# Choice of the toep2 slot for the last group's second-convolution filters on the tensor engine

A Trainium2 kernel in raw Bass, reviewed for correctness before it was run.

## The reference

~~~python
import numpy as np
import jax
import jax.numpy as jnp
def _softmax(x, axis=-1):
    return jax.nn.softmax(x, axis=axis)
def _gelu(x):
    return jax.nn.gelu(x, approximate=True)
def _silu(x):
    return jax.nn.silu(x)
def _sigmoid(x):
    return jax.nn.sigmoid(x)
def _layernorm(x, axis=-1, eps=1e-05):
    m = jnp.mean(x, axis=axis, keepdims=True)
    v = jnp.var(x, axis=axis, keepdims=True)
    return (x - m) / jnp.sqrt(v + eps)
def _scatter_add(tgt, idx, src, axis=0):
    return tgt.at[idx].add(src)
def _segment_sum(src, seg, n):
    return jax.ops.segment_sum(src, seg, n)
kernel_name = 'mk_conv_preact_d2_conv_nchw384_r2_940166'
def setup_inputs(seed: int=0):
    np.random.seed(seed)
    _w = jnp.asarray
    def _rec_inputs():
        import jax
        import jax.numpy as jnp
        _gk = jax.random.key(seed)
        x = -0.0001476 + 0.9999 * jax.random.normal(jax.random.fold_in(_gk, 1), (32, 192, 56, 56), jnp.float32)
        return x
    x = _rec_inputs()
    def _L0_conv_setup():
        import jax, jax.numpy as jnp
        import numpy as np
        DIM = 192
        KERNEL = 31
        PAD = KERNEL // 2
        key = jax.random.key(seed)
        k1, k2 = jax.random.split(key)
        x = jax.random.normal(k1, (32, DIM, 56, 56), dtype=jnp.float32)
        weight = jax.random.normal(k2, (DIM, 1, KERNEL, KERNEL), dtype=jnp.float32)
        bias_term = jnp.zeros((DIM,), dtype=jnp.float32)
        return {'x': x, 'weight': weight, 'bias_term': bias_term}
    _L0_conv_all = _L0_conv_setup()
    _L0_conv_in = {k: v for k, v in _L0_conv_all.items() if k in ('weight', 'bias_term')}
    del _L0_conv_all
    def _L1_conv_setup():
        import jax, jax.numpy as jnp
        import numpy as np
        from jax import lax
        PLANES = 192
        N_POINTS = 4
        KERNEL_SIZE = 11
        INIT_RADIUS = 2.0 * (2.0 / KERNEL_SIZE)
        def _make_kernels(weight_coord, radius, weights):
            K = KERNEL_SIZE
            lin = jnp.linspace(-1.0, 1.0, K)
            gy, gx = jnp.meshgrid(lin, lin, indexing='ij')
            kernel_coord = jnp.stack([gy, gx], axis=0).reshape(2, K * K)
            diff = weight_coord[:, :, None, :] - kernel_coord.T[None, None, :, :]
            diff = jnp.transpose(diff, (0, 1, 3, 2)).reshape(1, N_POINTS, 2, K, K)
            d = jax.nn.relu(1.0 - jnp.abs(diff).sum(axis=2) / radius)
            kernels = jnp.matmul(weights, d.reshape(1, N_POINTS, K * K)).reshape(PLANES, K, K)
            kernels = jnp.flip(jnp.transpose(kernels, (0, 2, 1)), axis=1)
            return kernels
        key = jax.random.key(seed)
        k1, k2, k3 = jax.random.split(key, 3)
        x = jax.random.normal(k1, (16, PLANES, 32, 32), dtype=jnp.float32)
        weight_coord = jnp.clip(0.2 * jax.random.normal(k2, (1, N_POINTS, 2), dtype=jnp.float32), -1.0, 1.0)
        radius = jnp.full((1, N_POINTS, 1, 1), INIT_RADIUS, dtype=jnp.float32)
        weights = 0.02 * jax.random.normal(k3, (1, PLANES, N_POINTS), dtype=jnp.float32)
        return {'x': x, 'weight_coord': weight_coord, 'radius': radius, 'weights': weights}
    _L1_conv_all = _L1_conv_setup()
    _L1_conv_in = {k: v for k, v in _L1_conv_all.items() if k in ('weight_coord', 'radius', 'weights')}
    del _L1_conv_all
    return {'x': x, 'L0_conv_weight': _L0_conv_in['weight'], 'L0_conv_bias_term': _L0_conv_in['bias_term'], 'L1_conv_weight_coord': _L1_conv_in['weight_coord'], 'L1_conv_radius': _L1_conv_in['radius'], 'L1_conv_weights': _L1_conv_in['weights']}
def reference(x, L0_conv_weight, L0_conv_bias_term, L1_conv_weight_coord, L1_conv_radius, L1_conv_weights):
    import jax
    import jax.numpy as jnp
    def _L0_conv_ref(x, weight, bias_term):
        import jax, jax.numpy as jnp
        import numpy as np
        DIM = 192
        KERNEL = 31
        PAD = KERNEL // 2
        out = jax.lax.conv_general_dilated(x, weight, window_strides=(1, 1), padding=[(PAD, PAD), (PAD, PAD)], dimension_numbers=('NCHW', 'OIHW', 'NCHW'), feature_group_count=DIM)
        return out + bias_term[None, :, None, None]
    def _L1_conv_ref(x, weight_coord, radius, weights):
        import jax, jax.numpy as jnp
        import numpy as np
        from jax import lax
        PLANES = 192
        N_POINTS = 4
        KERNEL_SIZE = 11
        INIT_RADIUS = 2.0 * (2.0 / KERNEL_SIZE)
        def _make_kernels(weight_coord, radius, weights):
            K = KERNEL_SIZE
            lin = jnp.linspace(-1.0, 1.0, K)
            gy, gx = jnp.meshgrid(lin, lin, indexing='ij')
            kernel_coord = jnp.stack([gy, gx], axis=0).reshape(2, K * K)
            diff = weight_coord[:, :, None, :] - kernel_coord.T[None, None, :, :]
            diff = jnp.transpose(diff, (0, 1, 3, 2)).reshape(1, N_POINTS, 2, K, K)
            d = jax.nn.relu(1.0 - jnp.abs(diff).sum(axis=2) / radius)
            kernels = jnp.matmul(weights, d.reshape(1, N_POINTS, K * K)).reshape(PLANES, K, K)
            kernels = jnp.flip(jnp.transpose(kernels, (0, 2, 1)), axis=1)
            return kernels
        kernels = _make_kernels(weight_coord, radius, weights)
        pad = KERNEL_SIZE // 2
        out = lax.conv_general_dilated(x, kernels[:, None, :, :], window_strides=(1, 1), padding=[(pad, pad), (pad, pad)], dimension_numbers=('NCHW', 'OIHW', 'NCHW'), feature_group_count=PLANES)
        return out
    def _gn(v, G=32, eps=1e-05):
        B_, C_, H_, W_ = v.shape
        g = v.reshape(B_, G, C_ // G, H_, W_)
        m = jnp.mean(g, axis=(2, 3, 4), keepdims=True)
        s = jnp.var(g, axis=(2, 3, 4), keepdims=True)
        return ((g - m) / jnp.sqrt(s + eps)).reshape(v.shape)
    def _ln_c(v, eps=1e-06):
        m = jnp.mean(v, axis=1, keepdims=True)
        s = jnp.var(v, axis=1, keepdims=True)
        return (v - m) / jnp.sqrt(s + eps)
    def _ln_t(v, eps=1e-05):
        m = jnp.mean(v, axis=-1, keepdims=True)
        s = jnp.var(v, axis=-1, keepdims=True)
        return (v - m) / jnp.sqrt(s + eps)
    def _to_tokens(v):
        B_, C_, H_, W_ = v.shape
        return v.reshape(B_, C_, H_ * W_).transpose(0, 2, 1)
    def _from_tokens(t, like):
        B_, C_, H_, W_ = like.shape
        return t.transpose(0, 2, 1).reshape(B_, C_, H_, W_)
    x = x + _L0_conv_ref(_gn(x), L0_conv_weight, L0_conv_bias_term)
    x = x + _L1_conv_ref(_gn(x), L1_conv_weight_coord, L1_conv_radius, L1_conv_weights)
    return x
_drawn_inputs = setup_inputs
def setup_inputs(seed=0):
    import zlib
    import numpy as np
    out = dict(_drawn_inputs(seed))
    spreads = {'L0_conv_bias_term': (0.0, 2.0), 'L1_conv_radius': (0.3636363744735718, 0.6)}
    factors = {'L1_conv_weight_coord': 43.915, 'L1_conv_weights': 30.854}
    for name, (base, spread) in spreads.items():
        noise = np.random.default_rng([zlib.crc32(name.encode()), seed]).standard_normal(out[name].shape)
        drawn = base * np.exp(spread * noise) if base else spread * noise
        out[name] = jnp.asarray(drawn.astype(out[name].dtype))
    for name, factor in factors.items():
        out[name] = (out[name] * factor).astype(out[name].dtype)
    return out
~~~

## The kernel before

This version failed with a data race:

~~~text
RaceCondition: Single-core race (core 0)
READ(toep2) without proper synchronization with prior op WRITE(toep2) that updates toep2_landed1 to 11920, but this READ only waited on toep2_landed1 >= 11904. The prior op is SDMA packets on HWDGE queue of SP (qSPDynamicHW) engines 0,1,2,3,4,5,6,7,8,9,10,11,12,13,14,15 (#3451 on engine 0).
Prior Instruction I-1158 :  SP DMACopy wait:S[conv_done]>=378 out=[dt.float32@toep2_set+2016:[[8064, 16], [224, 9], [1, 84]]] in=[dt.float32@padded2_set+378500:[[4, 16], [104, 9], [1, 84]]] queue=qSPDynamicHW mode=Copy oob_is_err=True cce_op=AluOpType.bypass single_packet=False ant_dge_precooked=False  update:S[toep2_landed1]+=16
Current Instruction I-5991 :  PE Matmult wait:S[toep2_landed0]>=12032 out=[dt.float32@acc_set+2048:[[4096, 112], [1, 448]]] in=[dt.float32r@x_hi_set+3456:[[4896, 128], [1, 448]], dt.float32r@toep2_set+3584:[[4032, 128], [2, 112]]] start_tensor_calc=True stop_tensor_calc=False tile_size=(128, 128) tile_position=(0, 0) 
~~~

Parts that the change does not touch are left out, as marked.

~~~python
from contextlib import ExitStack
import concourse.bass as bass
from concourse import mybir
ALU = mybir.AluOpType
ACT = mybir.ActivationFunctionType
AX_X = mybir.AxisListType.X
F32 = mybir.dt.float32
F32R = mybir.dt.float32r
P = 128
B, C, H, W = 32, 192, 56, 56
GROUPS = 32
CG = C // GROUPS
BANDS = 4
HB = 16
HB_LAST = H - (BANDS - 1) * HB
RUN = HB * W
HALF = RUN // 2
HALVES = H * W // HALF
M = 2 * H
JW = W // 2
N = JW * B
BANK = 512
JH = JW // 2
WP = W + 4
JE = JH + 1
N_D = JE * B
JQ = JH // 2
JZ = JQ + 1
N_HALVED = 3 * JZ
N_OP = {1: (2 * JE + N_HALVED) * B, 2: 3 * N_D}
AT_EVEN = 0
AT_D = JE + 1
AT_D2 = AT_D + 2 * JE
AT_MEMBERS = AT_D2 + 2 * JZ
AT_ODD = AT_MEMBERS + JZ + 1
N_T = AT_ODD + JE + 1
CP = 96
CT = C // CP
K1, K2 = 31, 11
POINTS = 4
EPS = 1e-5
X_RING = 4
P_RING = 2
T_RING = 2
I_RING = 1
AHEAD = 2
FIRST, SECOND = 1, 2
F_PLACES = 2
PLACES = [0, N_OP[1], 2 * N_OP[1]]
N_PLACES = 2 * N_OP[1] + N_OP[2]
PATTERN = [x for c in range(CG) for x in ((FIRST, c), (SECOND, (c - 2) % CG))]
SLOTS = len(PATTERN)
FIRST_SLOTS = [s for s in range(SLOTS) if PATTERN[s][0] == FIRST]
SECOND_SLOTS = [s for s in range(SLOTS) if PATTERN[s][0] == SECOND]
LATE_SLOTS = [s for s in SECOND_SLOTS if PATTERN[s][1] >= CG - 2]
NORM_STEPS = 15
# ... lines 57 to 101 left out
def slots(i):
    if not isinstance(i, int) or 2 <= i < GROUPS:
        return list(range(SLOTS))
    return [s for s in range(SLOTS) if 0 <= channel(i, s)[1] < GROUPS]
# ... lines 106 to 108 left out
def job(i, s):
    if isinstance(i, int) and not 2 <= i < GROUPS:
        return sum(len(slots(k)) for k in range(i)) + slots(i).index(s)
    return i * SLOTS + (s + CG - 2 - SLOTS)
def ring(i, s, size):
    return job(i if isinstance(i, int) else 2, s) % size
def first_ordinal(i, s):
    return i * CG + PATTERN[s][1]
LAST_SHORT = 8
def last_place(i, s):
    if not isinstance(i, int) or i < GROUPS or channel(i, s)[1] != GROUPS - 1:
        return None
    return {0: 0, 1: 1, 2: 2, 5: 0}.get(PATTERN[s][1])
def place(i, s):
    if isinstance(i, int) and i >= GROUPS:
        return PLACES[(job(i, s) - (GROUPS * SLOTS - LAST_SHORT)) % 3]
    return PLACES[PATTERN[s][1] % F_PLACES] if PATTERN[s][0] == FIRST else PLACES[F_PLACES]
def place_free(i, s):
    if isinstance(i, int) and i >= GROUPS:
        return job(i, s) - 2
    conv, n = PATTERN[s][0], job(i, s)
    if conv == FIRST:
        if isinstance(i, int) and i < 2:
            firsts = [(a, b) for a in range(2) for b in slots(a) if PATTERN[b][0] == FIRST]
            at = firsts.index((i, s)) - F_PLACES
# ... lines 134 to 146 left out
def earlier(i, s):
    here = slots(i)
    if s != here[0]:
        return i, here[here.index(s) - 1]
    if isinstance(i, int) and i == 0:
        return None
    return i - 1, slots(i - 1)[-1]
MEASURED = {0: [0, 1], 1: [2], 4: [3], 6: [4, 5]}
MEASURED_SECOND_GROUP = {6: [0, 1, 2], 8: [3, 4, 5]}
NORM1_SLOT = 8
LAST_FIRST = FIRST_SLOTS[-1]
def on_gpsimd(i):
    return not isinstance(i, int) or i >= 2
def norm2_group(i, s):
    if not isinstance(i, int):
        return i - 1 if s == 2 else None
    if i == 1:
# ... lines 164 to 167 left out
def norm_ordinal(conv, g):
    if conv == FIRST:
        return 0 if isinstance(g, int) and g == 0 else g * 2 - 1
    return norm2_ordinal(g)
def norm2_ordinal(i):
    return 2 * GROUPS - 1 if isinstance(i, int) and i == GROUPS - 1 else i * 2 + 2
def positive(value):
    return not isinstance(value, int) or value > 0
def conv_norm_kernel(nc, x, weight1, bias, coord, radius, weight2, out):
    f1, f2 = Filter(K1, -1), Filter(K2, 0)
    with ExitStack() as ctx:
        def sb(name, shape, dt=F32):
            return ctx.enter_context(nc.sbuf_tensor(name, shape, dt))
        def sem(name):
            return ctx.enter_context(nc.semaphore(name))
# ... lines 183 to 189 left out
        gathered = yt[0:B, JH * B:JH * B + HALVES * CG * 6]
        toep1 = sb("toep1", [P, T_RING, f1.block], F32R)
        toep2 = sb("toep2", [P, T_RING, f2.block], F32R)
        bias_all = sb("bias_all", [P, C])
        part1 = sb("part1", [P, 2, CG, 6])
# ... lines 195 to 203 left out
        acc = ctx.enter_context(nc.psum_tensor("acc", [P, P_RING, 4, BANK], F32))
        padded1 = nc.dram_tensor("padded1", [C, 2, f1.padded], F32)
        padded2 = nc.dram_tensor("padded2", [C, 2, f2.padded], F32)
# ... lines 207 to 211 left out
        params_landed = sem("params_landed")
        toep1_landed = [sem(f"toep1_landed{k}") for k in range(T_RING)]
        toep2_landed = [sem(f"toep2_landed{k}") for k in range(T_RING)]
        bufs_zeroed = sem("bufs_zeroed")
        area2_zeroed = sem("area2_zeroed")
# ... lines 217 to 256 left out
        AREAS = [[0, f1.padded],
                 [W1_FIRST + K1 * K1 + k * f2.padded for k in range(4)],
                 [2 * CG * RUN, 2 * CG * RUN]]
        WORK_START = [W1_FIRST + K1 * K1, AREAS[1][3] + f2.padded, CG * RUN]
        WORKS = [2, 2, 1]
# ... lines 262 to 267 left out
        TEMPS = WORK_START[0] + 2 * f1.K * 2 * (f1.D + f1.sums)
# ... lines 269 to 278 left out
        STAGES = [[(f1, 0, 0), (f1, 0, 1)],
                  [(f2, 0, 0), (f2, 0, 1), (f2, 1, 0), (f2, 1, 1)],
                  [(f1, 1, 0), (f1, 1, 1)]]
        BEFORE = [0, 2, 6, 8]
# ... lines 283 to 320 left out
        BUFS_ZEROED = 3 + 2 * I_RING + sum(len(margins(0, u)) + len(untapped(0, u)) for u in range(len(STAGES[0])))
# ... lines 322 to 375 left out
        def _(sp):
            def load_x(g):
                for q in range(BANDS):
                    sp.dma_start(raw_band(g, q, 0, CG), dram_band(x_dram, g, q, 0, CG)).then_inc(x_landed, 16)
            def load_toeplitz(m, place, f, padded, toep, landed):
                for q in range(BANDS):
                    (lo, hi), rows = f.windows[q], band_rows(q)
                    first = HB - rows
                    for e in range(2):
                        src = bass.AP(padded, m * (2 * f.padded) + e * f.padded + (lo - HB * q + f.pad + first) * f.cell,
                                      [[f.cell, rows], [f.period, f.L], [1, (hi - lo) * f.cell]])
                        slabs = toep[2 * (HB * q + first) + e:2 * HB * (q + 1):2, place, :].rearrange(
                            "p (k n) -> p k n", n=f.slab)
                        sp.dma_start(slabs[:, :, lo * f.cell:hi * f.cell].bitcast(F32), src).then_inc(landed[place], 16)
# ... lines 390 to 426 left out
            sp.wait_ge(toep_zeroed, 1)
            for m in range(T_RING):
                load_toeplitz1(m, m)
            store_filters(0, CG, CP // 2)
            def filters_and_first_loads(k):
# ... lines 432 to 439 left out
                if k == 4:
                    filters_stored()
                    sp.wait_ge(toep_zeroed, 2)
                    for m in range(T_RING):
                        load_toeplitz2(m, m)
                if k == 5:
# ... lines 446 to 453 left out
            def next_toeplitz(i, s):
                conv, g, c = channel(i, s)
                m = g * CG + (c + T_RING)
                if not isinstance(m, int) or m < C:
                    (load_toeplitz1 if conv == FIRST else load_toeplitz2)(m, c % T_RING)
            def last_filters(n):
                at = n - (GROUPS * SLOTS - LAST_SHORT)
# ... lines 461 to 467 left out
            def iteration(i):
                for s in slots(i):
                    n = job(i, s)
                    if positive(n):
                        sp.wait_ge(conv_done, n)
                        if isinstance(i, int) and i >= GROUPS and s != slots(GROUPS)[0]:
                            last_filters(n)
                        else:
                            next_toeplitz(*earlier(i, s))
                        if isinstance(i, int) and i == GROUPS - 1 and s == SLOTS - 1:
                            sp.wait_ge(idle_cleared, 3)
                            load_last(0)
                        if isinstance(i, int) and i == GROUPS and s == slots(i)[0]:
                            load_last(1)
                    if isinstance(i, int) and i < 2:
                        filters_and_first_loads(n)
                    if s == 5 and not (isinstance(i, int) and i < 2):
                        sp.wait_ge(residual_added, job(i, 3) + 1)
                        store(i - 2, CG // 2, CG)
                    if s == 7 and not (isinstance(i, int) and (i == 0 or i + 2 >= GROUPS)):
                        if positive(i - 1):
                            sp.wait_ge(out_stored, (i - 1) * (16 * BANDS * 2))
                        sp.wait_ge(x_landed, (i + 1) * (16 * BANDS))
                        if isinstance(i, int) and i == 1:
                            filters_stored()
                        load_x(i + 2)
# ... lines 494 to 604 left out
        def _(act):
# ... lines 606 to 710 left out
            def iteration(i):
                peeled = isinstance(i, int)
                for s in slots(i):
                    after, then = later(i, s, AHEAD), later(i, s, AHEAD + 1)
# ... lines 715 to 747 left out
        def _(dve):
# ... lines 749 to 852 left out
            def statistics2(i, s, halves=(0, 1)):
                if halves[0] == 0:
                    dve.wait_ge(residual_added, job(i, s) + 1)
                    nc.vector.memset(wait_carrier[:], 0.0)
                conv, g, c = channel(i, s)
                statistics(part2, parts2_ready, g, c, halves)
            for u in range(len(STAGES[0])):
                for part in margins(0, u):
                    nc.vector.memset(part, 0.0).then_inc(bufs_zeroed, 1)
                for part in untapped(0, u):
                    nc.vector.memset(part, 0.0).then_inc(bufs_zeroed, 1)
            for at in (AT_EVEN, AT_ODD - 1, AT_ODD + JE):
                nc.vector.memset(xt[:, at * B:(at + 1) * B], 0.0).then_inc(bufs_zeroed, 1)
            for k in range(I_RING):
                nc.vector.memset(image(k)[:, :, 0:1], 0.0).then_inc(bufs_zeroed, 1)
                nc.vector.memset(image(k)[:, :, 1 + W:], 0.0).then_inc(bufs_zeroed, 1)
            dve.wait_ge(bufs_zeroed, BUFS_ZEROED)
            nc.vector.memset(acc[B * (BANDS - 1):P], 0.0).then_inc(acc_zeroed, 1)
            def sum_taps(u):
                dve.wait_ge(taps_laid, 2 * (u + 1))
                pair = work(0, u).rearrange("p k o (m s) -> p k o s m", s=2)
                for o in range(2):
                    nc.vector.tensor_tensor(work_sums(0, u)[:, :, o, 0:f1.D // 2], pair[:, :, o, 0, :], pair[:, :, o, 1, :],
                                            ALU.add).then_inc(sums_ready, 1)
                dve.wait_ge(sums_ready, sums_done(0, u) - 1)
                add_halved(0, u, nc.vector).then_inc(sums_ready, 1)
            def low_taps(u):
                dve.wait_ge(w_hi_ready, 2 * u + 1)
                nc.vector.tensor_tensor(padded_rows(0, u, 1).bitcast(F32R)[:, :, :, 0:f1.D], work(0, u),
                                        padded_rows(0, u, 0)[:, :, :, 0:f1.D], ALU.subtract).then_inc(w_lo_ready, 1)
            def low_sums(u):
                dve.wait_ge(w_hi_ready, 2 * u + 2)
                dve.wait_ge(sums_ready, sums_done(0, u))
                nc.vector.tensor_tensor(padded_rows(0, u, 1).bitcast(F32R)[:, :, :, f1.D:f1.L], work_sums(0, u),
                                        padded_rows(0, u, 0)[:, :, :, f1.D:f1.L], ALU.subtract).then_inc(w_lo_ready, 1)
            def first_statistics(k):
                dve.wait_ge(x0_landed[k], 16 * BANDS)
                for c in (2 * k, 2 * k + 1):
                    statistics(part1, parts1_ready, 0, c)
            sum_taps(0)
            dve.wait_ge(params_landed, 16 * 3)
            nc.vector.reciprocal(radius_inverse[:], radius_all[:]).then_inc(radius_inverted, 1)
            sum_taps(1)
            low_taps(0)
            low_sums(0)
            low_taps(1)
            low_sums(1)
            for k in range(CG // 2):
                first_statistics(k)
            normalisation(0, 0, part1, parts1_ready, norm1, 0)
            for s in slots(0)[:AHEAD]:
                transpose_in(0, s)
                differences(0, s)
                low_inner(0, s)
                low(0, s)
            def iteration(i):
                peeled = isinstance(i, int)
                for s in slots(i):
                    conv, g, c = channel(i, s)
                    n = job(i, s)
                    after, before = later(i, s, AHEAD), earlier(i, s)
                    measure_next = not (peeled and (i == 0 or i >= GROUPS - 1))
                    measured = (MEASURED_SECOND_GROUP if peeled and i == 1 else MEASURED) if measure_next else {}
                    group2 = norm2_group(i, s)
                    after_norm2 = s == 4 and len(slots(i)) == SLOTS
                    early2 = s == 2 and group2 is not None
                    early1 = s == NORM1_SLOT and measure_next and len(slots(i)) == SLOTS
                    measure_before = (before is not None and PATTERN[before[1]][0] == FIRST
                                      and not (before[1] == 0 and len(slots(i)) == SLOTS))
                    def second_normalisation():
                        if group2 is not None:
                            normalised = None if peeled and i == 1 else later(i, s, AHEAD if s == SLOTS - 1 else 1)
                            normalised = normalised and job(*normalised) + 1
                            if early2:
                                return normalised
                            else:
                                normalisation(norm2_ordinal(group2), group2, part2, parts2_ready, norm2, n, normalised)
                    if early2:
                        normalisation_begins(norm2_ordinal(group2), group2, part2, parts2_ready, n)
                    if early1:
                        normalisation_begins(i * 2 + 1, i + 1, part1, parts1_ready, n)
                    if after:
                        transpose_in(*after)
                    if conv == FIRST:
                        if after and not on_gpsimd(after[0]):
                            differences(*after)
                        if measure_before:
                            statistics2(*before)
                        normalised = second_normalisation()
                        if after_norm2:
                            statistics2(i, 0)
                        if s in measured and s == min(measured):
                            dve.wait_ge(x_landed, (i + 1) * (16 * BANDS))
                        for c1 in measured.get(s, []):
                            statistics(part1, parts1_ready, i + 1, c1)
                        if not early1 and s == NORM1_SLOT and measure_next:
                            normalisation(i * 2 + 1, i + 1, part1, parts1_ready, norm1, n, job(i, LAST_FIRST) + 1)
                        combine(i, s)
                        low_first = after and not on_gpsimd(after[0])
                        if low_first:
                            low_inner(*after)
                            low(*after)
                        outputs(i, s)
                        transpose_out(i, s)
                        if after and not low_first:
                            low_inner(*after)
                        if not low_first:
                            add_residual(i, s)
                        if early2:
                            normalisation_ends(norm2_ordinal(group2), norm2, normalised)
                        if early1:
                            normalisation_ends(i * 2 + 1, norm1, job(i, LAST_FIRST) + 1)
                        if after and not low_first:
                            low(*after)
                        if low_first:
                            add_residual(i, s)
                    else:
                        if measure_before:
                            statistics2(*before, (0,))
                        if after and not on_gpsimd(after[0]):
                            differences(*after)
                        if group2 is not None:
                            statistics2(*before, (1,))
                            second_normalisation()
                        for c1 in measured.get(s, []):
                            statistics(part1, parts1_ready, i + 1, c1, (0,))
                        outputs(i, s)
                        if measure_before and group2 is None:
                            statistics2(*before, (1,))
                        for c1 in measured.get(s, []):
                            statistics(part1, parts1_ready, i + 1, c1, (1,))
                        transpose_out(i, s)
                        low_first = after and not on_gpsimd(after[0])
                        if low_first:
                            low_inner(*after)
                            low(*after)
                        add_residual(i, s)
                        if after and not low_first:
                            low_inner(*after)
                            low(*after)
                    if peeled and i == 0 and n == CG - 1 - AHEAD:
                        dve.wait_ge(last_band_zeroed, 2)
                        dve.wait_ge(x_landed, 16 * BANDS)
                        for c1 in range(CG):
                            statistics(part1, parts1_ready, 1, c1)
                        normalisation(1, 1, part1, parts1_ready, norm1, n + 1, job(0, LAST_FIRST) + 1)
            iteration(0)
            iteration(1)
            with dve.Fori(2, GROUPS - 1) as i:
                iteration(i)
            for k in range(GROUPS - 1, GROUPS + 2):
                iteration(k)
        @block.tensor
        def _(pe):
            pe.wait_ge(acc_zeroed, 1)
            def toeplitz(toep, f, place, part, k):
                return bass.AP(toep, place * f.block + k * f.slab + part, [[T_RING * f.block, P], [2, M]])
            def last_toeplitz(block, part, k):
                return bass.AP(toep1, block * f2.block + k * f2.slab + part, [[T_RING * f1.block, P], [2, M]])
            def convolve(i, s, f, toep, place_of_toep):
                n, at, p = job(i, s), place(i, s), ring(i, s, P_RING)
                done = [p2_done, None, u_done, None, conv_done] if f.halved else [p2_done, None, conv_done]
                before_outer = 3 if f.halved else 1
                for k, (bank, column, start, shift, held, count, matrices) in enumerate(f.products()):
                    if k == before_outer:
                        pe.wait_ge(lo_ready, n + 1)
                        if positive(n + 1 - P_RING):
                            pe.wait_ge(image_ready, n + 1 - P_RING)
                    def outputs(m):
                        return max(0, -(m + shift)), min(count, held - (m + shift))
                    matrices = sorted(matrices, key=lambda x: outputs(x[0])[0] - outputs(x[0])[1])
                    for m, w in matrices:
                        j0, j1 = outputs(m)
                        dst = acc[0:M, p, bank, (column + j0) * B:(column + j1) * B]
                        cols = slice(at + (start + j0 + m + shift) * B, at + (start + j1 + m + shift) * B)
                        for part, src in ((0, x_hi), (0, x_lo), (1, x_hi)):
                            block = last_place(i, s)
                            stationary = (toeplitz(toep, f, place_of_toep, part, w) if block is None
                                          else last_toeplitz(block, part, w))
                            last = nc.tensor.matmul(dst, stationary, src[:, cols],
                                                    start=(m == matrices[0][0] and part == 0 and src is x_hi),
                                                    stop=(m == matrices[-1][0] and part == 1), skip_group_check=True)
                    if done[k] is not None:
                        last.then_inc(done[k], 1)
            def iteration(i):
                for s in slots(i):
                    n = job(i, s)
                    pe.wait_ge(lo_inner_ready, n + 1)
                    if positive(n + 1 - P_RING):
                        pe.wait_ge(y_ready, n + 1 - P_RING)
                    conv, g, c = channel(i, s)
                    f, toep, landed = (f1, toep1, toep1_landed) if conv == FIRST else (f2, toep2, toep2_landed)
                    block = last_place(i, s)
                    if block is not None:
                        pe.wait_ge(last_landed[block], 16 * 2 * BANDS * (2 if c == 5 else 1))
                    elif isinstance(i, int) and i >= GROUPS and g == GROUPS - 1:
                        pe.wait_ge(landed[c - 3], (g * CG // T_RING + 1) * (16 * 2 * BANDS))
                    else:
                        pe.wait_ge(landed[c % T_RING],
                                   g * (16 * 2 * BANDS * CG // T_RING) + 16 * 2 * BANDS * (c // T_RING + 1))
                    convolve(i, s, f, toep, c % T_RING)
            iteration(0)
            iteration(1)
            with pe.Fori(2, GROUPS) as i:
                iteration(i)
            iteration(GROUPS)
            iteration(GROUPS + 1)
_INS = ["x", "L0_conv_weight", "L0_conv_bias_term", "L1_conv_weight_coord", "L1_conv_radius", "L1_conv_weights"]
def kernel(**inputs):
    import numpy as _np
    import concourse.bacc as _bacc
    from concourse.bass_utils import run_bass_kernel_spmd as _run
    nc = _bacc.Bacc("TRN2", target_bir_lowering=False, num_devices=1)
    arrays, args = {}, []
    for name in _INS:
        a = _np.ascontiguousarray(inputs[name])
        arrays[f"in_{name}_dram"] = a
        args.append(nc.dram_tensor(f"in_{name}_dram", a.shape, mybir.dt.from_np(a.dtype), kind="ExternalInput").ap())
    out = nc.dram_tensor("out_0_dram", (B, C, H, W), F32, kind="ExternalOutput").ap()
    conv_norm_kernel(nc, *args, out)
    r = _run(nc, [arrays], core_ids=[0])
    return r.results[0]["out_0_dram"]
~~~

## The change

In the tail, channels 0, 1, 2 and 5 of the last group take their second-convolution Toeplitz blocks from idle `toep1` space, while channels 3 and 4 stay in `toep2`. They are loaded early, each into the slot that frees first, so their slot parity is the reverse of the usual `c % T_RING`. The change makes the matmuls read the slot whose landing semaphore they already wait on, which should remove the reported race and leave every other job as it was.

~~~diff
--- before.py
+++ after.py
@@ -1049,9 +1049,10 @@
                         pe.wait_ge(landed[c - 3], (g * CG // T_RING + 1) * (16 * 2 * BANDS))
                     else:
                         pe.wait_ge(landed[c % T_RING],
                                    g * (16 * 2 * BANDS * CG // T_RING) + 16 * 2 * BANDS * (c // T_RING + 1))
-                    convolve(i, s, f, toep, c % T_RING)
+                    swapped = isinstance(i, int) and i >= GROUPS and g == GROUPS - 1
+                    convolve(i, s, f, toep, (c + 1) % T_RING if swapped else c % T_RING)
             iteration(0)
             iteration(1)
             with pe.Fori(2, GROUPS) as i:
                 iteration(i)
~~~

## The check

The check is the build for the chip, then a run in the instruction-level simulator with its race detector on. The run must end, and the outputs must be finite and agree with the reference within bounds. The ways it can end:

A. it passes
B. a data race: two accesses to the same memory (SBUF, PSUM or DRAM) that nothing orders, a PSUM bank conflict among them
C. a semaphore race: a wait that different increments can meet, or an increment or clear that is not ordered with a wait and can change what the wait sees
D. deadlock or hang: instructions wait on each other for ever, whether the build finds the cycle, the simulator stops, or the run times out
E. NaN or inf turns up in an output or on the way
F. wrong values: finite, but they differ from the reference by more than the check allows
G. a read of memory that was never written or still holds another tile's data, or an access out of bounds
H. the build refuses the kernel: no space, an operand or instruction that the hardware rules do not allow, or a check of the builder such as low-precision accumulation
I. the chip stops the program with an error

## The review, before the run

**What the edit reaches.** `swapped` needs an integer `i >= GROUPS` and `g == 31`. Those are jobs 378–383: c = 0, 1, 2, 3 in iteration 32 and c = 4, 5 in iteration 33. `last_place` sends c = 0, 1, 2, 5 to `last_toeplitz`, which ignores `place_of_toep`. Only c = 3 (job 381) and c = 4 (job 382) change, to slots 0 and 1.

**Does this match the loads?** The race message decodes cleanly.
- `f2.block` is 4032/2 = 2016, so destination +2016 is slot 1.
- Source offset 378500 = 190·2·996 + 20, so m = 190, which is c = 4. It is issued after `conv_done >= 378`, when job 377 (group 30, c = 5, slot 1) has finished.
- The matching c = 3 load therefore belongs in slot 0 after job 376. `last_filters` is not fully shown, but `landed[c - 3]` agrees.

**Counts.** Slot 0 holds m = 0..184 even and slot 1 holds m = 1..185 odd, 93 loads of 128 each, or 11904. The 94th load brings each to 12032, and `(186 // 2 + 1) * 128` = 12032. The reported race on c = 3 is closed.

**Other tail buffers, checked.**
- `place_free = job - 2` covers operand reuse. Job 376 follows job 372, 377 follows 374, and 378 follows 375.
- The accumulator ring is unchanged and guarded by `y_ready` and, before the outer products, by `image_ready`.
- Zero columns in `toep2` depend only on the band window, so any channel may use either slot.
- c = 5 waits for 256 on `last_landed[0]`. Its second load is in hidden lines.
- Arithmetic, dtypes and shapes are untouched.

**Least trusted place: the sync engine's iteration 33.** The loader chooses with `if isinstance(i, int) and i >= GROUPS and s != slots(GROUPS)[0]: last_filters(n)`, otherwise `next_toeplitz(*earlier(i, s))`.
- `slots(32)` is [1, 3, 5, 7, 9, 11], so the excluded slot is 1. That exclusion is meant for (32, 1), which must still load m = 185.
- `slots(33)` is [1, 3], so (33, 1) also takes the `else`.
- There `earlier(33, 1)` is (32, 11), which is second convolution, g = 31, c = 3. Then m = 186 + 3 + 2 = 191, which passes `m < C`, and `load_toeplitz2(191, 3 % T_RING)` writes `toep2` slot 1.

The load is redundant, because c = 5 reads block 0 of `toep1`. It is guarded only by `sp.wait_ge(conv_done, 382)`, meaning job 381 is done. Job 382 is c = 4, and after this edit it reads slot 1. Nothing orders those reads against the eight DMAs. The matmuls waited for `toep2_landed1 >= 12032`, while the stray DMAs carry it past that. With the old parity c = 4 read slot 0, so the stray write missed it.

**Is iteration 33 run on the sync engine?** Its call list is in hidden lines. The tensor and vector engines both run `GROUPS + 1`. The ordinary schedule needed (33, 1) here to load m = 191. The test says `i >= GROUPS` with `slots(GROUPS)`, not `i == GROUPS`, and `load_last(1)` separately demands `i == GROUPS`. All this suggests that the call remains. If the sync engine stops at iteration 32, the stray load does not exist and the fix looks complete.

**Other outcomes.** The stray increments on `toep2_landed1` could be reported as a semaphore race, but the m = 190 loads were issued several jobs earlier, so the data conflict is likelier. A hang would need the c = 5 load to be missing. Wrong values alone would need a mistake in unseen tail code.

Chances: A 29%, B 55%, C 4%, D 3%, E 1%, F 6%, G 1%, H 0.5%, I 0.5%.

Forecast: B.

## The result

The version failed with a data race.

~~~text
RaceCondition: Single-core race (core 0)
WRITE(toep2) without proper synchronization with prior op READ(toep2) which is PE instruction #21260, but this WRITE is only synchronized with PE instructions through #21258. The current op is SDMA packets on HWDGE queue of SP (qSPDynamicHW) engines 0,1,2,3,4,5,6,7,8,9,10,11,12,13,14,15 (#3475 on engine 0).
Prior Instruction I-6024 :  PE Matmult out=[dt.float32@acc_set:[[4096, 112], [1, 448]]] in=[dt.float32r@x_lo_set:[[4896, 128], [1, 448]], dt.float32r@toep2_set+3584:[[4032, 128], [2, 112]]] start_tensor_calc=False stop_tensor_calc=False tile_size=(128, 128) tile_position=(0, 0) 
Current Instruction I-1188 :  SP DMACopy wait:S[conv_done]>=382 out=[dt.float32@toep2_set+2016:[[8064, 16], [224, 9], [1, 84]]] in=[dt.float32@padded2_set+380492:[[4, 16], [104, 9], [1, 84]]] queue=qSPDynamicHW mode=Copy oob_is_err=True cce_op=AluOpType.bypass single_packet=False ant_dge_precooked=False  update:S[toep2_landed1]+=16
~~~

## The repair

A later version passed the same check. Against the failing version:

~~~diff
--- before.py
+++ after.py
@@ -464,19 +464,19 @@
                 if at == 2:
                     load_toeplitz2(C - 2, 1)
                 if at == 3:
                     load_last(5)
             def iteration(i):
                 for s in slots(i):
                     n = job(i, s)
                     if positive(n):
                         sp.wait_ge(conv_done, n)
-                        if isinstance(i, int) and i >= GROUPS and s != slots(GROUPS)[0]:
+                        if isinstance(i, int) and i >= GROUPS and n > GROUPS * SLOTS - LAST_SHORT:
                             last_filters(n)
                         else:
                             next_toeplitz(*earlier(i, s))
                         if isinstance(i, int) and i == GROUPS - 1 and s == SLOTS - 1:
                             sp.wait_ge(idle_cleared, 3)
                             load_last(0)
                         if isinstance(i, int) and i == GROUPS and s == slots(i)[0]:
                             load_last(1)
                     if isinstance(i, int) and i < 2:
~~~

## Why

**The fault.** Two lines meet here, and the edit touched only one of them. The tensor engine now calls `convolve(i, s, f, toep, (c + 1) % T_RING if swapped else c % T_RING)`. The sync engine still chooses its tail loads with `if isinstance(i, int) and i >= GROUPS and s != slots(GROUPS)[0]`.

**The stray load.** `slots(32)` is [1, 3, 5, 7, 9, 11], so the test excludes slot 1. `slots(33)` is [1, 3], so (33, 1) is excluded too and runs `next_toeplitz(*earlier(i, s))`. `earlier(33, 1)` is (32, 11), which is second convolution, group 31, c = 3. That gives m = 31·6 + 3 + 2 = 191, which passes `m < C`, and the place is `3 % T_RING` = 1.

The message confirms each number:
- The source offset 380492 is 191·1992 + 20, so the filters are those of channel 191.
- The destination +2016 is slot 1, because a row of 4032 holds two blocks of 2016.
- The wait `S[conv_done]>=382` is `job(33, 1)`, and it covers jobs 0 to 381 only.

**The reader.** Job 382 is (33, 1) on the tensor engine, c = 4. After the edit it reads slot (4 + 1) % 2 = 1. The read at +3584 is 1568 = 7·224 elements into slot 1, so it is slab 7. The write covers nine slabs of slot 1, columns 0 to 83 of each, on 16 partitions, and so it overlaps. The output at the base of `acc` fits ring place 382 % 2 = 0. Operand `x_lo` with `start` false fits the second matmul of the first triple in job 382.

Nothing makes the DMA wait for job 382. The tool says this as a write ordered only through PE #21258 against a read that is #21260.

**Why the earlier version did not report it.** It stopped first at c = 3, job 381, which read slot 1 while waiting on `toep2_landed0`. With that parity c = 4 read slot 0. Slot 1's last reader was then job 381, which `conv_done >= 382` covers, so the redundant load met no reader. The edit cured the first race and moved c = 4 into the slot that the stray load writes.

**The repair.** Its one changed line replaces `s != slots(GROUPS)[0]` with `n > GROUPS * SLOTS - LAST_SHORT`, that is n > 376.
- (32, 1) has n = 376 and still loads the next block in the ordinary way.
- Jobs 377 to 381, and 383, take `last_filters` as before.
- Only (33, 1), n = 382, changes branch. It now calls `last_filters` with `at` = 6.

This is a cure. The load served no reader, since c = 5 takes its filters from `toep1` through `last_toeplitz`, and now it is not issued. The tensor engine's swap stays as it was.

**Not settled.** The evidence does not show why the tool names #21260 rather than an earlier read of job 382. It also does not show whether the stray increments on `toep2_landed1` would have been reported next.

## On a chip

Probably harmful: channel 191's filters can overwrite slot 1 while channel 190's matmuls still read it, which would give finite but wrong values in channel 190, depending on timing. This rests on the code and on the Trainium skill, page "Trainium Architecture — The Big Picture", which says that engines run in parallel and are ordered only by semaphores; no chip run is shown.

## The review in hindsight

The review was right, in letter and in cause. The deciding step was to leave the edited engine and walk the loader through the last iteration: "`slots(33)` is [1, 3], so (33, 1) also takes the `else`." From there it worked out m = 191, slot 1, the wait of 382 and the reader c = 4, and the tool message shows the first three and fits the fourth. It also explained why, with the old parity, the stray write missed the reads of c = 4.

Its main open point was whether the sync engine runs iteration 33, which stands in left-out lines. It argued from `slots(GROUPS)` and the separate `i == GROUPS` test that the call remained, and the DMA with `conv_done >= 382` shows that it did. The 29% left on passing reflects that gap fairly.

## What to carry to other kernels

When a change moves a reader to another slot of a ring, list every write to that slot, including loads that no one needs any more, and check how each write is ordered against the moved reader, and against the other readers and writes of that slot. A redundant load can miss every reader by luck under one slot parity and race with one under the other. In peeled tail iterations, evaluate each branch condition for every (iteration, slot) pair: a test written for the first slot of one iteration may match the same slot number in the next.
